# A change to a kernel

A Trainium2 kernel in raw Bass. Each change is traced through the code before it is run; then its result is given, and at the end why.

## The inputs

From the reference program:

~~~python
kernel_name = 'mk_lm_tower_d2_tok_ids512_r4_522131'
~~~

The reference program's inputs, by name, type and shape:

~~~text
x: int32 [64, 256]
L0_tok_weight: float32 [8000, 128]
L0_attn_Wqkv: float32 [384, 128]
L0_attn_temperature: float32 [8, 1, 1]
L0_attn_Wproj: float32 [128, 128]
L0_attn_bproj: float32 [128]
L0_ffn_W_router: float32 [128, 32]
L0_ffn_b_router: float32 [32]
L0_ffn_W_up: float32 [8, 128, 341]
L0_ffn_b_up: float32 [8, 341]
L0_ffn_W_down: float32 [32, 341, 128]
L0_ffn_b_down: float32 [32, 128]
L1_attn_Wq: float32 [128, 1024]
L1_attn_Wk: float32 [128, 1024]
L1_attn_Wv: float32 [128, 1024]
L1_attn_Wo: float32 [1024, 128]
L1_attn_bo: float32 [128]
L1_ffn_gate_w: float32 [128, 8]
L1_ffn_gate_b: float32 [8]
L1_ffn_w1: float32 [8, 128, 256]
L1_ffn_b1: float32 [8, 256]
L1_ffn_w2: float32 [8, 256, 128]
L1_ffn_b2: float32 [8, 128]
~~~

## The kernel

This version passes the check below. Parts that the changes do not touch are left out, as marked.

~~~python
from contextlib import ExitStack
import concourse.bass as bass
from concourse import mybir
F32 = mybir.dt.float32
F16 = mybir.dt.float16
F32R = mybir.dt.float32r
BF16 = mybir.dt.bfloat16
U32 = mybir.dt.uint32
U16 = mybir.dt.uint16
I32 = mybir.dt.int32
ALU = mybir.AluOpType
ACT = mybir.ActivationFunctionType
AX = mybir.AxisListType
P = 128
C = 128
NTOK = 64 * 256
# ... lines 17 to 26 left out
H1 = 8
E1, F1 = 8, 256
BIG = 1e30
UT = P
PORTS = ((0, 13), (13, 21), (21, 26), (26, 32))
NK = len(PORTS)
XR, WR, YR = 11, 6, 4
REGS = [(g1 - g0) * TG * P + UT for g0, g1 in PORTS]
AREAS = [E1 * (r + UT) for r in REGS]
BASES = [sum(AREAS[:k]) for k in range(NK)]
# ... lines 37 to 42 stand in the diff
    return [k for k, (g0, g1) in enumerate(PORTS) if g0 <= g < g1][0]
# ... lines 44 to 51 stand in the diff
            steps.append(unit)
    return steps, at
def first(i):
    return isinstance(i, int) and i == 0
class Steps:
    def __init__(self, eng, sem, base=0):
        self.eng, self.sem, self.base, self.n = eng, sem, base, 0
    def done(self, ins):
        ins.then_inc(self.sem, 1)
        self.n += 1
    def wait(self):
        self.eng.wait_ge(self.sem, self.base + self.n)
def lm_tower(nc, x, L0_tok_weight, L0_attn_Wqkv, L0_attn_temperature, L0_attn_Wproj, L0_attn_bproj,
# ... lines 65 to 67 left out
    with ExitStack() as ctx:
        def sb(name, shape, dt=F32):
            return ctx.enter_context(nc.sbuf_tensor(name, shape, dt))
        def sem(name):
            return ctx.enter_context(nc.semaphore(name))
# ... lines 73 to 79 left out
        spread_rows = nc.dram_tensor("spread_rows", (sum(AREAS), XW), F32).ap()
        bundle = nc.dram_tensor("bundle", (E1, P, WB), F32).ap()
# ... lines 82 to 86 left out
        ident = sb("ident", [P, P])
# ... lines 88 to 106 left out
        ids = sb("ids", [P, NT], U32)
        vo_place = sb("vo_place", [P, 4, 2 * TG * C])
        pr_place = sb("pr_place", [P, 3, 2 * TG * C])
        def group_view(place, k):
            return place[:, k].rearrange("p (q j c) -> p q j c", q=2, j=TG)
        idst = sb("idst", [P, 4, TG], U32)
        xg = vo_place[:, 0:2].rearrange("p k (q j c) -> p (k q) j c", q=2, j=TG)
# ... lines 114 to 119 left out
        xn = group_view(vo_place, 2)
        xT = vo_place[:, 3].rearrange("p (q t) -> p q t", q=2)
        kk = group_view(pr_place, 0)
# ... lines 123 to 126 left out
        oo = group_view(pr_place, 1)
        oT = pr_place[:, 2].rearrange("p (q t) -> p q t", q=2)
# ... lines 129 to 138 left out
        before = sb("before", [P, P])
# ... lines 140 to 142 left out
        half16 = vo_place[:, 0:2].rearrange("p k n -> p (k n)").bitcast(U16)
        thr = sb("thr", [P, 1])
        thrh = sb("thrh", [P, 1])
        thrw = sb("thrw", [P, 2], U32)
# ... lines 147 to 167 left out
        idx = sb("idx", [P, 4, TG], U32)
# ... lines 169 to 193 left out
        vo = vo_place[:].rearrange("p (q j) n -> p q j n", q=2)
# ... lines 195 to 197 left out
        pr_flat = pr_place[:].rearrange("p k n -> p (k n)")
# ... lines 199 to 204 left out
        b1n = sb("b1n", [E1, F1])
# ... lines 206 to 209 left out
        xr4s = [kb[:, o:o + 8 * XW].rearrange("p (k j c) -> p k j c", k=2, j=TG) for o in (0, 1552)]
# ... lines 211 to 216 left out
        topi = sb("topi", [P, TG, 8], U32)
# ... lines 218 to 222 left out
        row0 = sb("row0", [P, NK, E1], I32)
        desti = sb("desti", [P, 2, TG], I32)
        dest = sb("dest", [P, 2, TG])
        nextrow = sb("nextrow", [P, NK, E1])
# ... lines 227 to 229 left out
        pos = sb("pos", [P, 2, TG], U32)
        padrow = sb("padrow", [P, XW])
        ends = sb("ends", [1, NK, E1], U32)
        ui = sb("ui", [P, NK], I32)
        uf = sb("uf", [P, NK])
        row0f = sb("row0f", [P, NK, E1])
        nun = sb("nun", [P, E1])
        nuni = sb("nuni", [P, E1], U32)
        cun = sb("cun", [P, E1])
        past = sb("past", [P, E1])
        ux = sb("ux", [P, 1])
        ur = sb("ur", [P, 1])
        unit_x = sb("unit_x", [P, NK], U32)
        unit_r = sb("unit_r", [P, NK], U32)
        pcf = pc[:].rearrange("p e t -> p (e t)")
        b2s = pcf[:, 3072:4096].rearrange("p (x c) -> p x c", x=E1)
# ... lines 246 to 254 stand in the diff
        with ExitStack() as early:
            def sbe(name, shape):
                return early.enter_context(nc.sbuf_tensor(name, shape, F32))
            wqn = sbe("wqn", [P, H1 * C])
            wkn = sbe("wkn", [P, H1 * C])
            wvn = sbe("wvn", [P, H1 * C])
            won = sbe("won", [P, H1, C])
        wqk_part = [sb(f"wqk_part{k}", [P, H1, C], F32R) for k in range(2)]
        wvo_part = [sb(f"wvo_part{k}", [P, H1, C], F32R) for k in range(2)]
# ... lines 264 to 355 left out
        head_mm = sem("head_mm")
        h3_ready = sem("h3_ready")
        h3_out = [sem(f"h3_out{p}") for p in range(2)]
        NB = NTOK // (2 * P)
        GBANK, VBANK, SBANK, TBANK, OBANK = 0, 2, (3, 4), 5, 1
        S_LAG, N_LAG, T_LAG, O_LAG = 1, 2, 3, 4
        def there(u, count=NB * H1):
# ... lines 363 to 372 left out
        lg4_ready = sem("lg4_ready")
        gap_ready = sem("gap_ready")
        gap_exp = sem("gap_exp")
        mask_ready = sem("mask_ready")
        rank_mm = sem("rank_mm")
        rank_read = sem("rank_read")
        twice = sem("twice")
        pos_ready = sem("pos_ready")
        spread = sem("spread")
        padded = sem("padded")
# ... lines 383 to 388 stand in the diff
        yw_ready = sem("yw_ready")
        upu_mm = sem("upu_mm")
        hTu_ready = sem("hTu_ready")
        yu_ready = sem("yu_ready")
        z_out = [sem(f"z_out{q}") for q in range(YR)]
        z_in = [sem(f"z_in{p}") for p in range(2)]
        res_step = sem("res_step")
        res_ready = sem("res_ready")
        out_done = [sem(f"out_done{p}") for p in range(2)]
        NU = E0 // 4
        NP = NG // 2
        STEPS, STEP_AT = place_steps()
        INSIDE = len(STEP_AT)
# ... lines 402 to 407 stand in the diff
            return bank[7] if c < INSIDE else bank[(7, 5)[(c - INSIDE) % 2]]
        def free_at(c):
            return c if c <= INSIDE else c - 1
        def given(t, q):
            return 16 * len([v for v in range(t) if v % YR == q])
        HALF = NG * P // 2
        HIGH = 14
# ... lines 415 to 421 stand in the diff
        def rounds(eng, one):
            for w in range(2):
                one(0, w)
            for v in range(1, NP // 2 - 1):
                for w in range(2):
                    one(v, w)
            for w in range(2):
                one(NP // 2 - 1, w)
        def within(i):
            return not isinstance(i, int) or 0 <= i < NP
        block = ctx.enter_context(nc.Block())
        @block.sync
        def _(sp):
# ... lines 435 to 450 left out
            def store_rows(g, p):
                sp.wait_ge(p_ready, g + 1)
                sp.dma_start(xrow_g[bass.ds(g, 1)].rearrange("a p j c -> (a p) j c"), xr[:, p]).then_inc(stored_x[p], 16)
            def one(v, w):
# ... lines 455 to 458 left out
                for p in range(2):
                    g = 2 * i + p
                    sp.wait_ge(h1_ready, g + 1)
                    sp.dma_start(hbuf_g[bass.ds(g, 1)].rearrange("a p j c -> (a p) j c"), h1[:, p]).then_inc(stored[p], 16)
# ... lines 463 to 468 left out
            def load_up(u, p):
                sp.dma_start(wup[:, p], L0_ffn_W_up[bass.ds(u, 1)].rearrange("a h f -> (a h) f")).then_inc(wup_in[p], 16)
            def load_down(e, p):
                w = L0_ffn_W_down[bass.ds(e, 1)].rearrange("a f h -> (a f) h")
                sp.dma_start(wdn[:, p, 0:2], w[0:2 * P].rearrange("(k p) h -> p k h", p=P)).then_inc(wdn_in[p], 16)
                sp.dma_start(wdn[0:FCH[2], p, 2], w[2 * P:FF]).then_inc(wdn_in[p], 16)
                sp.dma_start(wdn[FCH[2]:FCH[2] + 1, p, 2], L0_ffn_b_down[bass.ds(e, 1)]).then_inc(wdn_in[p], 16)
# ... lines 476 to 487 left out
            def load_h2(n, p):
                sp.dma_start(hx[:, p], hbuf_b[bass.ds(n, 1)].rearrange("a p j c -> (a p) j c")).then_inc(h2_in[p], 16)
# ... lines 490 to 496 left out
            sp.wait_ge(consts4, 10 + 3 * NK)
            for k in range(NK):
                sp.dma_start(spread_rows[BASES[k] + E1 * REGS[k]:BASES[k] + AREAS[k]].rearrange("(j p) c -> p j c", p=P),
                             padrow[:].unsqueeze(1).to_broadcast([P, E1, XW])).then_inc(w_d2, 16)
            def make_bundle():
                sp.wait_ge(w_d2, 16 * (3 + NK))
                sp.wait_ge(b1_ready, 1)
                place = bundle.rearrange("x p c -> p x c")
                sp.dma_start(place[:, :, 0:F1], w1s).then_inc(bundled, 16)
                sp.dma_start(place[:, :, F1:F1 + 2 * C], w2s).then_inc(bundled, 16)
                sp.dma_start(place[:, :, F1 + 2 * C:F1 + 2 * C + 2], b1T[:]).then_inc(bundled, 16)
                sp.dma_start(place[:, :, F1 + 2 * C + 2:WB], b2s).then_inc(bundled, 16)
            def pad_regions(k):
                g1 = PORTS[k][1]
                sp.wait_ge(table_step, PER_TABLE * k + 1)
                for e in range(E1):
                    end = sp.value_load(ends[0:1, k, e:e + 1], min_val=0, max_val=BASES[k] + E1 * REGS[k] - UT)
                    sp.dma_start(spread_rows[bass.ds(end, UT)], padrow[:]).then_inc(padded, 16)
                sp.wait_ge(bundled, 64)
                sp.wait_ge(padded, 16 * E1 * (k + 1))
# ... lines 517 to 532 stand in the diff
                    sp.dma_start(out_g[bass.ds(c - 2, 1)].rearrange("a p j c -> (a p) j c"), res[:, c % 2]).then_inc(out_done[c % 2], 16)
                if c < NG:
                    k = portion(c)
                    if c == PORTS[k][0]:
                        for q in range(YR):
                            sp.wait_ge(z_out[q], given(UNIT0[k + 1], q))
                        for q in range(2):
                            sp.wait_ge(h3_out[q], 16 * PORTS[k][1])
                    sp.dma_start(zx[:, c % 2], zbuf_g[bass.ds(c, 1)].rearrange("a p j c -> (a p) j c")).then_inc(z_in[c % 2], 16)
                    sp.dma_start(h3x[:, c % 2], h3buf_g[bass.ds(c, 1)].rearrange("a p j c -> (a p) j c")).then_inc(z_in[c % 2], 16)
            def store_h(n):
                sp.wait_ge(h3_ready, n + 1)
                sp.dma_start(h3buf_b[bass.ds(n, 1)].rearrange("a p j c -> (a p) j c"), h3[:, n % 2]).then_inc(h3_out[n % 2], 16)
            for u in range(NB * H1):
                n, h = u // H1, u % H1
                i, p = n // 2, n % 2
                if h == 1 and n + 2 < NB:
# ... lines 550 to 554 left out
                if u == 2 * H1:
                    make_bundle()
                for k in range(NK):
                    if (i, p, h) == (PORTS[k][1] + 1, 1, 4):
                        pad_regions(k)
                if u + 2 in STEP_AT and STEPS[STEP_AT[u + 2]][0] is not None:
                    load_unit(STEPS[STEP_AT[u + 2]][0])
                if u in RESULT_AT:
                    turn_result(RESULT_AT[u])
            store_h(NB - 1)
# ... lines 565 to 572 stand in the diff
                    turn_result(late + 2)
            for c in range(PORTS[NK - 1][0], NG + 2):
                turn_result(c)
            for p in range(2):
                sp.wait_ge(out_done[p], 16 * (NG // 2))
        @block.gpsimd
        def _(pool):
            pool.memset(ident[:], 0.0).then_inc(consts, 1)
            pool.memset(ones[:], 1.0).then_inc(consts, 1)
            pool.memset(head[:], 1.0).then_inc(consts, 1)
            pool.memset(vv[:, :, :, C:C + 1], 1.0).then_inc(consts, 1)
            pool.wait_ge(consts, 4)
            pool.affine_select(out=ident[:], in_=ident[:], compare_op=ALU.not_equal, fill=1.0, base=0,
# ... lines 586 to 611 left out
            pool.memset(padrow[:, C + 1:XW].bitcast(U32), NOWHERE).then_inc(consts4, 1)
            for k in range(NK):
                pool.iota(row0[:, k], pattern=[[REGS[k], E1]], base=BASES[k], channel_multiplier=0).then_inc(consts4, 1)
                pool.iota(ui[:, k:k + 1], pattern=[[0, 1]], base=BASES[k], channel_multiplier=UT).then_inc(consts4, 1)
            pool.wait_ge(consts4, 4 + 2 * NK)
            pool.tensor_copy(which[:], whichi[:]).then_inc(consts4, 1)
            for k in range(NK):
# ... lines 619 to 625 left out
            pool.tensor_copy(identb[:], ident[:]).then_inc(consts4, 1)
            pool.wait_ge(consts4, 12 + 3 * NK)
# ... lines 628 to 630 left out
            def gather(g, w, p):
                q = 2 * w + p
                pool.tensor_copy(idst[:, q], ids[:, bass.ds(TG * g, TG)]).then_inc(idst_ready, 1)
                pool.wait_ge(idst_ready, g + 1)
                pool.nop(nofuse=True)
                for j in range(TG):
                    pool.indirect_dma_start(out=xg[:, q, j], out_offset=None, in_=L0_tok_weight,
                                            in_offset=bass.IndirectOffsetOnAxis(ap=idst[:, q, j:j + 1], axis=0))\
# ... lines 639 to 645 left out
            def keep_probs(g, p):
                pool.wait_ge(p_ready, g + 1)
                pool.nop(nofuse=True)
                pool.tensor_copy(pa[:, bass.ds(g * TG, TG)], pg[:, p]).then_inc(pa_ready, 1)
# ... lines 650 to 670 left out
            def take(e, q):
# ... lines 672 to 674 left out
                for c in range(TG):
                    pool.indirect_dma_start(out=xe[:, p, c], out_offset=None, in_=xrow,
                                            in_offset=bass.IndirectOffsetOnAxis(ap=idx[:, q, c:c + 1], axis=0))\
                        .then_inc(xe_in[p], 16)
            def give(e, p, q):
                pool.wait_ge(ye_ready, e + 1)
                pool.nop(nofuse=True)
                for c in range(TG):
                    pool.indirect_dma_start(out=hbuf, out_offset=bass.IndirectOffsetOnAxis(ap=idx[:, q, c:c + 1], axis=0),
                                            in_=ye[:, p, c], in_offset=None, compute_op=ALU.add).then_inc(added[p], 16)
# ... lines 685 to 710 left out
            def scatter(g, k, j):
# ... lines 712 to 715 left out
                pool.indirect_dma_start(out=spread_rows, out_offset=bass.IndirectOffsetOnAxis(ap=pos[:, k, j:j + 1], axis=0),
                                        in_=xr4s[g % 2][:, k, j], in_offset=None).then_inc(spread, 16)
            def residual(n):
                i, p = n // 2, n % 2
                pool.wait_ge(h2_in[p], 16 * (i + 1))
                if n >= 2:
                    pool.wait_ge(h3_ready, n - 1)
                pool.tensor_tensor(hb[:, p], hx[:, p], bo[:].unsqueeze(1).to_broadcast([P, 2, C]), ALU.add)\
                    .then_inc(hb_ready, 1)
            def give_unit(t):
# ... lines 726 to 732 stand in the diff
                if c >= 2:
                    pool.wait_ge(out_done[c % 2], 16 * (c // 2))
                pool.tensor_tensor(res[:, c % 2], zx[:, c % 2, :, 0:C], zx[:, c % 2, :, C:2 * C], ALU.add).then_inc(res_step, 1)
            def add_residual(c):
                pool.wait_ge(res_step, c + 1)
                pool.tensor_tensor(res[:, c % 2], res[:, c % 2], h3x[:, c % 2], ALU.add).then_inc(res_ready, 1)
            for u in range(NB * H1):
                n, h = u // H1, u % H1
                i, p = n // 2, n % 2
# ... lines 742 to 746 left out
                if u - 2 in STEP_AT and STEPS[STEP_AT[u - 2]][2] is not None:
                    give_unit(STEPS[STEP_AT[u - 2]][2])
# ... lines 749 to 761 left out
            for t in range(UNIT0[NK - 1], UNIT0[NK]):
                give_unit(t)
            for q in range(YR):
                pool.wait_ge(z_out[q], given(UNIT0[NK], q))
        @block.scalar
        def _(act):
            act.wait_ge(consts, 7)
            act.wait_ge(prep_t, 5)
            act.activation(ids[:], bank[0][:, 0:P], ACT.Copy).then_inc(ids_ready, 1)
            act.activation(wqkvT[:], bank[1][:, 0:3 * C], ACT.Copy).then_inc(prep_c, 1)
            act.activation(wprojT[:], bank[2][:, 0:C], ACT.Copy).then_inc(prep_c, 1)
            act.wait_ge(prep_t, 7)
            act.activation(headc[:], bank[3][:, 0:H0], ACT.Copy).then_inc(prep_c, 1)
            act.activation(mtemp[:], bank[4][:, 0:P], ACT.Copy).then_inc(prep_c, 1)
            def normalise(dst, src, a):
                for j in range(TG):
                    ins = act.activation(dst[:, j, 0:C], src[:, j], ACT.Identity, bias=nm[:, a, j:j + 1], scale=rs[:, a, j:j + 1])
# ... lines 779 to 787 left out
            def second_turned(g, p):
                act.wait_ge(x2T_mm, g + 1)
                act.activation(x2T[:, p], bank[4 * p + 3][:, :], ACT.Copy).then_inc(x2T_ready, 1)
# ... lines 791 to 793 left out
            def probs_turned(g, p):
                act.wait_ge(pT_mm, g + 1)
                act.activation(kb[:, bass.ds(g * P, P)], bank[4 * p + 3][:, 0:P], ACT.Copy).then_inc(pT_ready, 1)
            def one(v, w):
                i = 2 * v + w
                g0, r0 = 2 * i, 2 * (i - 1)
                for p in range(2):
                    act.wait_ge(xT_mm, g0 + p + 1)
                    act.activation(xT[:, p], bank[4 * p][:, :], ACT.Copy).then_inc(xT_ready, 1)
                for p in range(2):
                    for m in range(2):
                        b2 = bank[4 * p + 1 + m][:, :].rearrange("p (j n) -> p j n", j=2)
                        act.wait_ge(kv_mm, 2 * (g0 + p) + m + 1)
                        act.activation(kk[:, p, 2 * m:2 * m + 2], b2[:, :, 0:C], ACT.Relu).then_inc(kv_ready, 1)
                        act.activation(vv[:, p, 2 * m:2 * m + 2, 0:C], b2[:, :, C:2 * C], ACT.Copy).then_inc(kv_ready, 1)
# ... lines 809 to 811 left out
                for p in range(2):
                    act.wait_ge(q_mm, g0 + p + 1)
                    act.activation(qT[:, p], bank[4 * p][:, :], ACT.Relu).then_inc(q_ready, 1)
# ... lines 815 to 823 left out
                for p in range(2):
                    act.wait_ge(oT_mm, g0 + p + 1)
                    act.activation(oT[:, p], bank[4 * p + 1][:, :], ACT.Copy).then_inc(oT_ready, 1)
# ... lines 827 to 841 left out
            for k in range(0, 8, 2):
                act.wait_ge(pcT_mm, k + 1)
                act.activation(pc[:, 4 * k:4 * k + 4], bank[k][:, :].rearrange("p (e t) -> p e t", e=4), ACT.Copy).then_inc(pc_ready, 1)
            act.wait_ge(bup_mm, 1)
            act.activation(bupT[:, 0:2], bank[1][:, 0:16].rearrange("p (k u) -> p k u", k=2), ACT.Copy).then_inc(bup_ready, 1)
            act.activation(bupT[0:FCH[2], 2], bank[1][0:FCH[2], 16:24], ACT.Copy).then_inc(bup_ready, 1)
            words = kb[:].bitcast(U16)
            act.wait_ge(pT_ready, NG)
            act.activation(half16[:, HALF:2 * HALF], words[:, 2 * HALF + 1::2], ACT.Copy).then_inc(cnt_act_ready, 1)
            act.wait_ge(cnt_act_ready, 1)
            for b in range(COUNTS - 1):
                act.wait_ge(cand_ready, b + 1)
                act.activation(junk[:, HALF:2 * HALF], half16[:, HALF:2 * HALF], ACT.Sign, bias=candc[:, 0:1], scale=-1.0,
                               accum_out=cnta[:, 0:1]).then_inc(cnt_act_ready, 1)
                h, part = b // 3, b % 3
                if h < H1 and part == 1:
                    act.wait_ge(wT_mm, h + 1)
                    act.activation(wT[:], bank[2][:, 0:3 * C].rearrange("p (k c) -> p k c", k=3), ACT.Copy).then_inc(wT_ready, 1)
                if 1 <= h <= H1 and part == 0:
                    act.wait_ge(fold_mm, h)
                    act.activation(wqk[:, h - 1], bank[3][:, 0:C], ACT.Copy, scale=float(C) ** -0.5).then_inc(fold_ready, 1)
                    act.activation(wvo[:, h - 1], bank[3][:, C:2 * C], ACT.Copy).then_inc(fold_ready, 1)
                if b == 3 * H1 + 1:
                    act.wait_ge(b1_mm, 1)
                    act.activation(b1T[:].rearrange("p x k -> p k x"), bank[2][:, 0:2 * E1].rearrange("p (k x) -> p k x", k=2), ACT.Copy).then_inc(b1_ready, 1)
            act.wait_ge(bup_ready, 2)
            act.wait_ge(consts2, 10)
            def rows_turned(e):
                act.wait_ge(xeT_mm, e + 1)
                act.activation(xeT[:], bank[0][:, :], ACT.Copy).then_inc(xeT_ready, 1)
            def hidden(v, last):
                if not first(v):
                    act.wait_ge(ac_ready, 12 * v)
                act.activation(bupg[:, 0:2], bupT[:, 0:2, bass.ds(v, 1)].rearrange("p k a -> p (k a)"), ACT.Copy).then_inc(bup_ready, 1)
                act.activation(bupg[0:FCH[2], 2:3], bupT[0:FCH[2], 2, bass.ds(v, 1)], ACT.Copy).then_inc(bup_ready, 1)
                act.wait_ge(bup_ready, 4 + 2 * v)
                for q in range(4):
                    e = 4 * v + q
                    for k in range(3):
                        act.wait_ge(up_mm, 3 * e + k + 1)
                        act.activation(ac[0:FCH[k], k], bank[1 + k][0:FCH[k], :], ACT.Silu, bias=bupg[0:FCH[k], k:k + 1])\
# ... lines 883 to 890 left out
            def turned(n, p):
                act.wait_ge(xT3_mm, n + 1)
                act.activation(xT3[:, p], bank[VBANK][:, 0:2 * P], ACT.Copy)
                act.activation(x_part[0][:, p], bank[VBANK][:, 0:2 * P], ACT.Copy).then_inc(xT3_ready, 1)
            def exps(u, h):
# ... lines 896 to 899 left out
                act.activation(pr[:, h % 4, 0:P], s2[:, 0:P], ACT.Exp, bias=nmax[:, h % 4, 0:1],
                               accum_out=rsum[:, h % 4, 0:1])
                act.activation(pr[:, h % 4, P:3 * P], s2[:, P:3 * P], ACT.Exp, bias=nmax[:, h % 4, 1:2],
                               accum_out=rsum[:, h % 4, 1:2]).then_inc(exp_ready, 1)
            act.wait_ge(fold_ready, 2 * H1)
            act.activation(wqk_part[0][:], wqk[:], ACT.Copy).then_inc(part_ready, 1)
            act.activation(wvo_part[0][:], wvo[:], ACT.Copy).then_inc(part_ready, 1)
            turned(0, 0)
            def gates_turned(g):
                act.wait_ge(xT4_mm, g + 1)
                act.activation(xT4, bank[GBANK][:, :], ACT.Copy).then_inc(xT4_ready, 1)
            def gaps(g):
                act.wait_ge(gap_ready, g + 1)
                act.activation(tw[:, 1], gap[:], ACT.Exp).then_inc(gap_exp, 1)
            def unit_step(c):
                x, up, down = STEPS[c]
                act.wait_ge(xy_mm, c + 1)
                if x is not None:
                    act.activation(xTu[:, x % 2], xy_bank(c)[:, 0:P], ACT.Copy).then_inc(xTu_ready, 1)
# ... lines 919 to 931 stand in the diff
                    n = 2 * i + p
                    for h in range(H1):
                        u = H1 * n + h
                        if u - 1 in STEP_AT:
                            unit_step(STEP_AT[u - 1])
                        if (p, h) == (1, 1) and there(i - 1):
                            gates_turned(i - 1)
                        if h % 2 == 0:
                            act.wait_ge(g_mm, 4 * n + h // 2 + 1)
                            act.activation(gT[:, h // 2 % 2], bank[GBANK][:, :], ACT.Copy).then_inc(g_ready, 1)
                        if h < 4:
                            act.wait_ge(vo_mm, 4 * n + h + 1)
                            act.activation(vo[:, p, h % 2, (h // 2) * 512:(h // 2 + 1) * 512], bank[VBANK][:, :], ACT.Copy)\
                                .then_inc(vo_ready, 1)
                        if h == 5 and not (last and p == 1):
                            turned(n + 1, 1 - p)
                        if there(u - S_LAG):
                            exps(u - S_LAG, (h - S_LAG) % H1)
                        if (p, h) == (1, 5) and there(i - 1):
                            gaps(i - 1)
            heads(0, False)
            for i in range(1, NB // 2 - 1):
                heads(i, False)
            heads(NB // 2 - 1, True)
# ... lines 956 to 962 stand in the diff
            dve.wait_ge(w_in, 16 * 7)
            dve.tensor_copy(idrowf[:], idrow[:]).then_inc(prep_c, 1)
            dve.wait_ge(consts, 7)
            dve.tensor_scalar(headt[:], head[:], temp[:, 0:1], None, ALU.mult).then_inc(prep_c, 1)
            def stats(src, a, steps):
                for j in range(TG):
                    steps.done(dve.bn_stats(st[:, a, j], src[:, j]))
                steps.wait()
                dve.nop(nofuse=True)
                for j in range(TG):
# ... lines 973 to 975 left out
            def inv_sqrt(k, steps, v, y, t, h):
# ... lines 977 to 980 left out
                elif k == 1:
                    ins = dve.tensor_scalar(t.bitcast(U32), h.bitcast(U32), 1, None, ALU.logical_shift_right)
                elif k == 2:
                    ins = dve.tensor_scalar(y.bitcast(I32), t.bitcast(I32), -1.0, float(0x5F3759DF), ALU.mult, ALU.add)
                elif k == 3:
                    ins = dve.tensor_scalar(h, h, -0.5, None, ALU.mult)
                elif k % 3 == 1:
                    ins = dve.tensor_tensor(t, y, y, ALU.mult)
                elif k % 3 == 2:
                    ins = dve.tensor_tensor(t, t, h, ALU.mult)
                else:
                    ins = dve.scalar_tensor_tensor(out=y, in0=t, scalar=1.5, in1=y, op0=ALU.add, op1=ALU.mult)
                steps.done(ins)
            def roots(a, b, steps, used):
                if used:
                    dve.wait_ge(xn_ready, used[0])
                    if used[1] is not None:
# ... lines 998 to 1001 left out
                dve.scalar_tensor_tensor(out=nm[:, a:b], in0=mv[:, a:b, :, 0], scalar=-1.0, in1=rs[:, a:b],
                                         op0=ALU.mult, op1=ALU.mult).then_inc(root_ready, 1)
# ... lines 1004 to 1018 left out
            def router_probs(g, p, steps):
# ... lines 1020 to 1027 left out
                dve.tensor_tensor(pg[:, p], lg[:, p], sm[:, p].unsqueeze(2).to_broadcast([P, TG, E0]), ALU.mult)
                dve.tensor_tensor(xr[:, p, :, C:ROW], lg[:, p], sm[:, p].unsqueeze(2).to_broadcast([P, TG, E0]), ALU.mult)\
# ... lines 1030 to 1034 left out
            def one(v, w):
# ... lines 1036 to 1047 left out
                for p in range(2):
                    s4 = bank[4 * p + 1][:, 0:2 * (C + 1)].rearrange("p (b n) -> p b n", b=2)
                    dve.wait_ge(kvs_mm, g0 + p + 1)
                    dve.tensor_tensor(md[:, p, :, 0:C], s4[:, :, 0:C], mtemp[:].unsqueeze(1).to_broadcast([P, 2, C]), ALU.mult)
                    dve.tensor_tensor(md[:, p, :, C:C + H0], headc[:].unsqueeze(1).to_broadcast([P, 2, H0]),
                                      s4[:, :, C:C + 1].to_broadcast([P, 2, H0]), ALU.mult).then_inc(md_ready, 1)
                for p in range(2):
# ... lines 1055 to 1063 left out
                    for m in range(2):
                        for j in range(2):
                            o5 = ob[m][:, j * (C + H0):j * (C + H0) + C].rearrange("p (h d) -> p h d", h=H0)
                            last = dve.tensor_tensor(oo[:, p, 2 * m + j].rearrange("p (h d) -> p h d", h=H0), o5,
                                                     den[:, p, 2 * m + j].unsqueeze(2).to_broadcast([P, H0, D0]), ALU.mult)
# ... lines 1069 to 1104 left out
            dve.tensor_scalar(lanesh[:], lanes[:], -0.5, None, ALU.mult)
# ... lines 1106 to 1112 left out
            def settle(b, bit):
# ... lines 1114 to 1117 left out
                find.done(dve.tensor_scalar(keep[:], bank[0][:, 0:1], need[:, 0:1], bit, ALU.is_ge, ALU.mult))
# ... lines 1119 to 1132 left out
            find.done(dve.tensor_scalar(need[:], bank[0][:, 0:1], -1.0, float(CAP - 4 * HALF), ALU.mult, ALU.add))
            dve.wait_ge(cnt_act_ready, HIGH + 2)
            find.wait()
            find.done(dve.scalar_tensor_tensor(out=half16, in0=half16, scalar=thrh[:, 0:1], in1=words[:, 0::2],
                                               op0=ALU.is_equal, op1=ALU.mult))
# ... lines 1138 to 1150 left out
            find.done(dve.tensor_scalar(quota[:], bank[0][:, 0:1], -1.0, float(CAP), ALU.mult, ALU.add))
            find.wait()
            dve.tensor_scalar(diag[:, 0], ident[0:E0, 0:E0], thrw[0:E0, 0:1].bitcast(F32), None, ALU.mult)
            dve.tensor_scalar(diag[:, 1], ident[0:E0, 0:E0], quota[0:E0, 0:1], None, ALU.mult).then_inc(diag_ready, 1)
# ... lines 1155 to 1159 left out
            def rank(e, n):
                v = pc[:, bass.ds(e, 1)].rearrange("p a t -> p (a t)")
                n.done(dve.tensor_scalar(sel[:, 0], v, tq[:, 0, bass.ds(e, 1)], None, ALU.is_gt))
                n.done(dve.tensor_scalar(sel[:, 1], v, tq[:, 0, bass.ds(e, 1)], None, ALU.is_equal))
                n.wait()
                dve.tensor_tensor_scan(cum[:, 0], ones[:], sel[:, 0], 0.0, ALU.mult, ALU.add)
                dve.tensor_tensor_scan(cum[:, 1], ones[:], sel[:, 1], 0.0, ALU.mult, ALU.add).then_inc(cum_ready, 1)
            def place(e, n):
# ... lines 1168 to 1170 left out
                q = tq[:, 1, bass.ds(e, 1)]
# ... lines 1172 to 1180 left out
                dve.scalar_tensor_tensor(out=oneh[:], in0=slot16[:], scalar=edge[:, 1:2], in1=from0[:],
                                         op0=ALU.is_lt, op1=ALU.mult).then_inc(oneh_ready, 1)
            def number(e, q, n, guard):
# ... lines 1184 to 1194 left out
                if guard is not None:
                    dve.wait_ge(added[q % 2], guard)
                dve.tensor_copy(idx[:, q], cnt4[:]).then_inc(idx_ready, 1)
            def gates(e, p, n, guard):
# ... lines 1199 to 1201 left out
                n.done(dve.tensor_copy(gate[:, p], xe[:, p, :, bass.ds(C + e, 1)].rearrange("p c a -> p (c a)")))
                n.wait()
            def weigh(e, p):
                dve.wait_ge(dn_mm, e + 1)
                dve.tensor_tensor(ye[:, p], bank[4][:, :].rearrange("p (c h) -> p c h", c=TG),
                                  gate[:, p].unsqueeze(2).to_broadcast([P, TG, C]), ALU.mult).then_inc(ye_ready, 1)
# ... lines 1208 to 1251 left out
            def prep_norm(n, p):
# ... lines 1253 to 1255 left out
                for j in range(2):
                    ins = dve.tensor_scalar(xn3[:, j], hx[:, p, j], mv3[:, j, 0:1], r3[:, 0, j:j + 1], ALU.subtract, ALU.mult)
# ... lines 1258 to 1266 left out
            def norm_first(u, h):
                dve.wait_ge(rinv_ready, u + 1)
                dve.tensor_scalar(pr[:, h % 4, 0:P], pr[:, h % 4, 0:P], rinv[:, h % 4, 0:1], None, ALU.mult)
            def norm_rest(u, h):
                dve.tensor_scalar(pr[:, h % 4, P:3 * P], pr[:, h % 4, P:3 * P], rinv[:, h % 4, 1:2], None, ALU.mult)\
                    .then_inc(pr_ready, 1)
            def turn(u, h):
                dve.wait_ge(prT_mm, u + 1)
                if not isinstance(u, int) or u >= 2:
                    dve.wait_ge(head_mm, u - 1)
                dve.tensor_copy(prT[:, h % 2], bank[TBANK][:, 0:3 * P]).then_inc(prT_ready, 1)
            gate_steps = {"per": 0}
            dve.wait_ge(consts4, 10 + 3 * NK)
# ... lines 1280 to 1295 left out
            def gate_norm(g):
# ... lines 1297 to 1300 left out
                for j in range(TG):
                    ins = dve.tensor_scalar(xr4s[g % 2][:, 0, j, 0:C], hh[:, j], mv4[:, j, 0:1], r4[:, 0, j:j + 1], ALU.subtract, ALU.mult)
# ... lines 1303 to 1331 left out
            def gate_weights(g):
# ... lines 1333 to 1336 left out
                n_.done(dve.tensor_copy(xr4[:, :, :, C + 1:XW].bitcast(U32).rearrange("p k j a -> p k (j a)"), dest[:]))
# ... lines 1338 to 1341 left out
                n_.done(dve.tensor_tensor(tw[:, 1], tw[:, 1], tw[:, 0], ALU.mult))
                n_.wait()
                n_.done(dve.tensor_copy(xr4[:, :, :, C:C + 1].rearrange("p k j a -> p k (j a)"), tw[:]))
            def gate_place(g):
# ... lines 1346 to 1351 left out
                for k in range(2):
                    ins = dve.tensor_tensor(posm[:, k], hit[:, k], rk[:], ALU.mult)
# ... lines 1354 to 1373 left out
            def finish(n, q, i, p):
                dve.wait_ge(head_mm, H1 * n + H1)
# ... lines 1376 to 1381 left out
            def table(k, r):
# ... lines 1383 to 1388 left out
                elif r == 1:
                    n_.done(dve.tensor_scalar(nuni[:], nun[:], float(UT - 1), None, ALU.add))
# ... lines 1391 to 1394 left out
                elif r == 4:
                    n_.done(dve.tensor_tensor_scan(cun[:], ones[:, 0:E1], nun[:], 0.0, ALU.mult, ALU.add))
                    n_.done(dve.tensor_scalar(nun[:], nun[:], -float(UT), float(REGS[k]), ALU.mult, ALU.add))
                elif r == 5:
                    n_.done(dve.tensor_scalar(past[:], cun[:], slotc[:, 0:1], None, ALU.is_le, ALU.add, accum_out=ux[:, 0:1]))
                    n_.wait()
                    n_.done(dve.tensor_tensor(past[:], past[:], nun[:], ALU.mult))
                else:
                    n_.done(dve.tensor_scalar(unit_x[:, k:k + 1], ux[:], float(E1 - 1), None, ALU.min))
                    n_.done(dve.tensor_reduce(ur[:], past[:], AX.X, ALU.add))
                    n_.wait()
                    dve.tensor_tensor(unit_r[:, k:k + 1], uf[:, k:k + 1], ur[:], ALU.add).then_inc(table_ready, 1)
                    assert n_.n == PER_TABLE
            def unit_out(c):
                down = STEPS[c][2]
                if down is None:
                    return
                dve.wait_ge(yw_ready, down + 1)
# ... lines 1413 to 1420 stand in the diff
                    n = 2 * i + p
                    for h in range(H1):
                        u = H1 * n + h
                        if h in (1, 2, 3) and not (last and p == 1):
                            root = [prep_root, 5 * (h - 1)]
                        elif p == 0 and h in (5, 6, 7) and there(i - 1):
                            root = [gate_root, 5 * (h - 5)]
                        else:
                            root = [None, 0]
                        def root_step(root=root):
# ... lines 1431 to 1464 left out
                        for k in range(NK):
# ... lines 1466 to 1472 left out
            for i in range(2, NB // 2 - 1):
                slots(i, False)
            slots(NB // 2 - 1, True)
            U = NB * H1
# ... lines 1477 to 1486 left out
            finish(NB - 1, 1, NB // 2, 0)
# ... lines 1488 to 1496 left out
            for r in range(TABLE_PARTS):
                table(NK - 1, r)
# ... lines 1499 to 1507 left out
            for c in range(INSIDE, len(STEPS)):
                unit_out(c)
                for r in range(3):
                    if c - INSIDE == (4, 27, 38)[r] and late + r < PORTS[NK - 1][0]:
                        results(late + r)
            for c in range(PORTS[NK - 1][0], NG):
                results(c)
        @block.tensor
        def _(pe):
# ... lines 1517 to 1519 left out
            pe.transpose(bank[0][:, 0:P], idrowf[:], ident[:]).then_inc(prep_t, 1)
            for k in range(3):
                pe.transpose(bank[1][:, k * P:(k + 1) * P], wqkv_n[:, k], ident[:]).then_inc(prep_t, 1)
            pe.transpose(bank[2][:, 0:P], wproj_n[:], ident[:]).then_inc(prep_t, 1)
            pe.transpose(bank[3][:, 0:H0], head[:], ident[0:H0, 0:H0]).then_inc(prep_t, 1)
            pe.matmul(bank[4][:, 0:P], headt[:], head[:], start=True, stop=True).then_inc(prep_t, 1)
            pe.wait_ge(prep_c, 6)
            def second_turn(g, p):
# ... lines 1528 to 1530 left out
                for j in range(TG):
                    ins = pe.transpose(bank[4 * p + 3][:, j * P:(j + 1) * P], xr[:, p, j, 0:C], ident[:])
# ... lines 1533 to 1539 left out
            def turn_probs(g, p):
                pe.wait_ge(p_ready, g + 1)
                pe.transpose(bank[4 * p + 3][:, 0:P], pg[:, p].rearrange("p j e -> p (j e)"), ident[:]).then_inc(pT_mm, 1)
            def one(v, w):
                i = 2 * v + w
                g0, r0 = 2 * i, 2 * (i - 1)
                for p in range(2):
                    pe.wait_ge(xn_ready, g0 + p + 1)
                    for j in range(TG):
                        ins = pe.transpose(bank[4 * p][:, j * P:(j + 1) * P], xn[:, p, j], ident[:])
# ... lines 1550 to 1584 left out
                for p in range(2):
                    pe.wait_ge(o_ready, g0 + p + 1)
                    for j in range(TG):
                        ins = pe.transpose(bank[4 * p + 1][:, j * P:(j + 1) * P], oo[:, p, j], ident[:])
# ... lines 1589 to 1606 left out
            for k in range(8):
                for j in range(4):
                    ins = pe.transpose(bank[k][:, j * P:(j + 1) * P], pa[:, :, 4 * k + j], ident[:])
# ... lines 1610 to 1612 left out
            for k in range(3):
                ins = pe.transpose(bank[1][0:FCH[k], 8 * k:8 * k + 8], bup_n[:, k * P:k * P + FCH[k]], ident[0:8, 0:8])
# ... lines 1615 to 1626 left out
            for b in range(COUNTS):
                count(b)
                h, part = b // 3, b % 3
                if h < H1 and part == 0:
                    if h > 0:
                        pe.wait_ge(wT_ready, h)
                    for k, w in enumerate((wqn, wkn, wvn)):
                        ins = pe.transpose(bank[2][:, k * C:(k + 1) * C], w[:, h * C:(h + 1) * C], ident[:])
# ... lines 1635 to 1641 left out
                if b == 3 * H1:
                    pe.wait_ge(wT_ready, H1)
                    for k in range(2):
                        ins = pe.transpose(bank[2][:, k * E1:(k + 1) * E1], b1n[:, k * P:(k + 1) * P], ident[0:E1, 0:E1])
# ... lines 1646 to 1664 left out
            def turn_rows(e, p, guard):
                pe.wait_ge(xe_in[p], guard)
                for c in range(TG):
                    ins = pe.transpose(bank[0][:, c * P:(c + 1) * P], xe[:, p, c, 0:C], ident[:])
# ... lines 1669 to 1699 left out
            pe.wait_ge(consts4, 13 + 3 * NK)
# ... lines 1701 to 1703 left out
            def turned(n):
# ... lines 1705 to 1707 left out
                for j in range(2):
                    ins = pe.transpose(bank[VBANK][:, j * P:(j + 1) * P], xn3[:, j], ident[:])
# ... lines 1710 to 1721 left out
            def turns(u, h):
# ... lines 1723 to 1725 left out
                for k in range(3):
                    ins = pe.transpose(bank[TBANK][:, k * P:(k + 1) * P], pr[:, h % 4, k * P:(k + 1) * P], ident[:])
                ins.then_inc(prT_mm, 1)
            def sums(u, h, p, n):
# ... lines 1730 to 1734 left out
                        pe.wait_ge(h3_ready, n)
                v0, v1 = (vo[:, p, j, h * C:(h + 1) * C] for j in range(2))
                pe.matmul(o[:, 0:P], prT[:, h % 2, 0:P], v0, start=(h == 0), stop=False, skip_group_check=True)
                pe.matmul(o[:, P:2 * P], prT[:, h % 2, P:2 * P], v0, start=False, stop=False, skip_group_check=True)
                pe.matmul(o[:, P:2 * P], prT[:, h % 2, 2 * P:3 * P], v1, start=False, stop=(h == H1 - 1),
                          skip_group_check=True).then_inc(head_mm, 1)
            def unit_step(c):
                x, up, down = STEPS[c]
                if upto(free_at(c), 0):
                    pe.wait_ge(xTu_ready, upto(free_at(c), 0))
# ... lines 1745 to 1756 stand in the diff
                    pe.wait_ge(xTu_ready, up + 1)
# ... lines 1758 to 1764 stand in the diff
                for p in range(2):
                    n = 2 * i + p
                    for h in range(H1):
                        u = H1 * n + h
                        if h == 0:
                            pe.wait_ge(parts_split, n + 3)
                        if (p, h) == (1, 1) and there(i - 1):
                            pe.wait_ge(g_ready, 4 * n + 1)
                            gate_turn(i - 1)
# ... lines 1774 to 1809 left out
            def gate_turn(g):
                pe.wait_ge(xn4_ready, g + 1)
                for j in range(TG):
                    ins = pe.transpose(bank[GBANK][:, j * P:(j + 1) * P], xr4s[g % 2][:, 0, j, 0:C], ident[:])
# ... lines 1814 to 1831 left out
            for i in range(2, NB // 2 - 1):
                slots(i, False)
            slots(NB // 2 - 1, True)
            U = NB * H1
            scores(U - 1, H1 - 1, 1, NB - 1)
            turns(U - 3, H1 - 3)
            sums(U - 4, H1 - 4, 1, NB - 1)
            turns(U - 2, H1 - 2)
            sums(U - 3, H1 - 3, 1, NB - 1)
            turns(U - 1, H1 - 1)
            sums(U - 2, H1 - 2, 1, NB - 1)
            sums(U - 1, H1 - 1, 1, NB - 1)
# ... lines 1844 to 1849 left out
            pe.wait_ge(h3_ready, NB)
            for c in range(INSIDE, len(STEPS)):
# ... lines 1852 to 1871 left out
~~~

## The check

Each version is built for the chip and then run in the instruction-level simulator with its race detector on. The run must end, and the outputs must be finite and agree with the reference within bounds. A version can fail by a data race, a semaphore race, a deadlock, NaN or inf, wrong values, a read of memory that it has not written, or a refusal by the build. The simulator fills memory that was never written with NaN and refuses most reads of bytes that still belong to an earlier tile.

## Change 1, to the kernel above

~~~diff
--- before.py
+++ after.py
@@ -37,6 +37,8 @@
 NUNS = [2 * TG * (g1 - g0) + E1 for g0, g1 in PORTS]
 UNIT0 = [sum(NUNS[:k]) for k in range(NK + 1)]
 WB = F1 + 2 * C + 2 + C
+LAGS = (0, 1, 3)
+END0, ER = UNIT0[NK - 1], 12
 XW = C + 2
 NOWHERE = 1 << 20
 def portion(g):
@@ -44,8 +46,8 @@
 def place_steps():
     steps, at = [], {}
     for k, (g0, g1) in enumerate(PORTS):
-        for r in range(NUNS[k] + 2):
-            unit = [UNIT0[k] + r - d if 0 <= r - d < NUNS[k] else None for d in range(3)]
+        for r in range(NUNS[k] + LAGS[2]):
+            unit = [UNIT0[k] + r - d if 0 <= r - d < NUNS[k] else None for d in LAGS]
             slot = (g1 + 2) * 2 * H1 + r
             if slot < NTOK // (2 * P) * H1:
                 at[slot] = len(steps)
@@ -246,9 +248,19 @@
         xu = kb[:, 2592:2592 + XR * XW].rearrange("p (u c) -> p u c", u=XR)
         wu = pa[:].rearrange("p j e -> p (j e)")[:, 0:WR * WB].rearrange("p (u c) -> p u c", u=WR)
         xTu = pcf[:, 0:256].rearrange("p (u t) -> p u t", u=2)
-        hTu = pcf[:, 256:768].rearrange("p (u k t) -> p u k t", u=2, k=2)
-        yw = pcf[:, 768:1024].rearrange("p (u c) -> p u c", u=2)
-        yu = pcf[:, 1024:1536].rearrange("p (u c) -> p u c", u=YR)
+        hTu = pcf[:, 256:1024].rearrange("p (u k t) -> p u k t", u=3, k=2)
+        yw = pcf[:, 1024:1280].rearrange("p (u c) -> p u c", u=2)
+        yu = pcf[:, 1280:1792].rearrange("p (u c) -> p u c", u=YR)
+        vof = vo_place[:].rearrange("p k n -> p (k n)")
+        xu_end = pr_place[:].rearrange("p k n -> p (k n)")[:, 0:ER * XW].rearrange("p (u c) -> p u c", u=ER)
+        wu_end = vof[:, 0:6 * WB].rearrange("p (u c) -> p u c", u=6)
+        def xu_at(t):
+            return xu[:, t % XR] if t < END0 else xu_end[:, (t - END0) % ER]
+        def wu_at(t):
+            if t < END0:
+                return wu[:, t % WR]
+            q = (t - END0) % ER
+            return wu[:, q] if q < WR else wu_end[:, q - WR]
         zx = junk[:].bitcast(F32).rearrange("p (q j c) -> p q j c", q=2, j=TG)
         h3x = pcf[:, 2048:3072].rearrange("p (q j c) -> p q j c", q=2, j=TG)
         res = pcf[:, 3072:4096].rearrange("p (q j c) -> p q j c", q=2, j=TG)
@@ -383,6 +395,10 @@
         table_step = sem("table_step")
         table_ready = sem("table_ready")
         xu_in = [sem(f"xu_in{q}") for q in range(WR)]
+        end_in = xu_in + [sem(f"end_in{q}") for q in range(WR, ER)]
+        def end_there(j):
+            q = j % ER
+            return 32 * (j // ER + 1 + (len(range(q, END0, WR)) if q < WR else 0))
         xy_mm = sem("xy_mm")
         xTu_ready = sem("xTu_ready")
         bundled = sem("bundled")
@@ -402,6 +418,8 @@
         PER_TABLE = 11
         def upto(c, d):
             return sum(st[d] is not None for st in STEPS[:max(c, 0)])
+        def portion_of(t):
+            return [k for k in range(NK) if UNIT0[k] <= t < UNIT0[k + 1]][0]
         def xy_bank(c):
             return bank[6] if c < INSIDE else bank[(6, 1)[(c - INSIDE) % 2]]
         def up_bank(c):
@@ -415,7 +433,7 @@
         COUNTS = HIGH + 1 + 16 + 1
         RESULT_AT = {}
         for k, (g0, g1) in enumerate(PORTS):
-            ended = (g1 + 2) * 2 * H1 + NUNS[k] + 2 + 6
+            ended = (g1 + 2) * 2 * H1 + NUNS[k] + LAGS[2] + 5
             for g in range(g0, g1):
                 if ended + 4 * (g - g0) + 3 < NB * H1:
                     RESULT_AT[ended + 4 * (g - g0)] = g
@@ -517,16 +535,25 @@
                 sp.wait_ge(spread, 128 * g1)
                 sp.wait_ge(table_ready, k + 1)
             def load_unit(t):
-                k = [k for k in range(NK) if UNIT0[k] <= t < UNIT0[k + 1]][0]
+                k = portion_of(t)
                 j = t - UNIT0[k]
                 if t >= WR:
                     sp.wait_ge(yu_ready, t - WR + 1)
                 if t >= XR:
                     sp.wait_ge(z_out[(t - XR) % YR], given(t - XR + 1, (t - XR) % YR))
                 r = sp.value_load(unit_r[j:j + 1, k:k + 1], min_val=0, max_val=BASES[k] + AREAS[k] - UT)
-                sp.dma_start(xu[:, t % XR], spread_rows[bass.ds(r, UT)]).then_inc(xu_in[t % WR], 16)
+                sp.dma_start(xu_at(t), spread_rows[bass.ds(r, UT)]).then_inc(xu_in[t % WR], 16)
                 e = sp.value_load(unit_x[j:j + 1, k:k + 1], min_val=0, max_val=E1 - 1)
-                sp.dma_start(wu[:, t % WR], bundle[bass.ds(e, 1)].rearrange("a p c -> (a p) c")).then_inc(xu_in[t % WR], 16)
+                sp.dma_start(wu_at(t), bundle[bass.ds(e, 1)].rearrange("a p c -> (a p) c")).then_inc(xu_in[t % WR], 16)
+            def load_end(t):
+                j = t - END0
+                if j >= ER:
+                    sp.wait_ge(z_out[(t - ER) % YR], given(t - ER + 1, (t - ER) % YR))
+                r = sp.value_load(unit_r[j:j + 1, NK - 1:NK], min_val=0, max_val=BASES[NK - 1] + AREAS[NK - 1] - UT)
+                sp.dma_start(xu_at(t), spread_rows[bass.ds(r, UT)]).then_inc(end_in[j % ER], 16)
+                if j >= WR and j % 2 == 0:
+                    e = sp.value_load(unit_x[j:j + 1, NK - 1:NK], min_val=0, max_val=E1 - 1)
+                    sp.dma_start(wu_at(t), bundle[bass.ds(e, 1)].rearrange("a p c -> (a p) c")).then_inc(end_in[j % ER], 16)
             def turn_result(c):
                 if c >= 2:
                     sp.wait_ge(res_ready, c - 1)
@@ -565,8 +592,10 @@
             late = len(RESULT_AT)
             turn_result(late)
             pad_regions(NK - 1)
+            sp.wait_ge(yu_ready, END0)
+            sp.wait_ge(head_mm, NB * H1)
             for t in range(UNIT0[NK - 1], UNIT0[NK]):
-                load_unit(t)
+                load_end(t)
                 if t - UNIT0[NK - 1] == 2 * XR and late + 1 < PORTS[NK - 1][0]:
                     turn_result(late + 1)
                 if t - UNIT0[NK - 1] == 3 * XR and late + 2 < PORTS[NK - 1][0]:
@@ -726,7 +755,7 @@
                 pool.wait_ge(yu_ready, t + 1)
                 pool.nop(nofuse=True)
                 pool.indirect_dma_start(out=zbuf, out_offset=bass.IndirectOffsetOnAxis(
-                    ap=xu[:, t % XR, C + 1:XW].bitcast(U32), axis=0), in_=yu[:, t % YR], in_offset=None,
+                    ap=xu_at(t)[:, C + 1:XW].bitcast(U32), axis=0), in_=yu[:, t % YR], in_offset=None,
                     bounds_check=2 * NTOK - 1, oob_is_err=False).then_inc(z_out[t % YR], 16)
             def add_rows(c):
                 pool.wait_ge(z_in[c % 2], 32 * (c // 2 + 1))
@@ -919,13 +948,13 @@
                 if down is not None:
                     if down >= 2:
                         act.wait_ge(yu_ready, down - 1)
-                    act.activation(yw[:, down % 2], xy_bank(c)[:, P:2 * P], ACT.Copy, scale=xu[:, down % XR, C:C + 1])\
+                    act.activation(yw[:, down % 2], xy_bank(c)[:, P:2 * P], ACT.Copy, scale=xu_at(down)[:, C:C + 1])\
                         .then_inc(yw_ready, 1)
                 if up is not None:
                     act.wait_ge(upu_mm, up + 1)
                     for k in range(2):
-                        ins = act.activation(hTu[:, up % 2, k], up_bank(c)[:, k * P:(k + 1) * P], ACT.Relu,
-                                             bias=wu[:, up % WR, F1 + 2 * C + k:F1 + 2 * C + k + 1])
+                        ins = act.activation(hTu[:, up % 3, k], up_bank(c)[:, k * P:(k + 1) * P], ACT.Relu,
+                                             bias=wu_at(up)[:, F1 + 2 * C + k:F1 + 2 * C + k + 1])
                     ins.then_inc(hTu_ready, 1)
             def heads(i, last):
                 for p in range(2):
@@ -956,7 +985,23 @@
             exps(NB * H1 - 1, H1 - 1)
             gates_turned(NG - 1)
             gaps(NG - 1)
+            def load_weights(t):
+                j = t - END0
+                if j >= ER:
+                    act.wait_ge(yu_ready, t - ER + 1)
+                e = act.value_load(unit_x[j:j + 1, NK - 1:NK], min_val=0, max_val=E1 - 1)
+                act.dma_start(wu_at(t), bundle[bass.ds(e, 1)].rearrange("a p c -> (a p) c")).then_inc(end_in[j % ER], 16)
+            act.wait_ge(table_ready, NK)
+            act.wait_ge(yu_ready, END0)
+            for j in range(WR):
+                load_weights(END0 + j)
+            act.wait_ge(head_mm, NB * H1)
             for c in range(INSIDE, len(STEPS)):
+                x = STEPS[c][0]
+                if x is not None:
+                    ahead = x + WR - 1
+                    if (ahead - END0) % 2 and ahead - END0 >= WR and ahead < UNIT0[NK]:
+                        load_weights(ahead)
                 unit_step(c)
         @block.vector
         def _(dve):
@@ -1413,8 +1458,8 @@
                 if down >= YR:
                     dve.wait_ge(z_out[down % YR], 16 * (down // YR))
                 dve.nop(nofuse=True)
-                dve.scalar_tensor_tensor(out=yu[:, down % YR], in0=wu[:, down % WR, F1 + 2 * C + 2:WB],
-                                         scalar=xu[:, down % XR, C:C + 1], in1=yw[:, down % 2], op0=ALU.mult, op1=ALU.add)\
+                dve.scalar_tensor_tensor(out=yu[:, down % YR], in0=wu_at(down)[:, F1 + 2 * C + 2:WB],
+                                         scalar=xu_at(down)[:, C:C + 1], in1=yw[:, down % 2], op0=ALU.mult, op1=ALU.add)\
                     .then_inc(yu_ready, 1)
             def slots(i, last):
                 for p in range(2):
@@ -1745,12 +1790,15 @@
                 if upto(free_at(c), 2):
                     pe.wait_ge(yw_ready, upto(free_at(c), 2))
                 if x is not None:
-                    pe.wait_ge(xu_in[x % WR], 32 * (x // WR + 1))
-                    ins = pe.transpose(xy_bank(c)[:, 0:P], xu[:, x % XR, 0:C], ident[:])
+                    if x < END0:
+                        pe.wait_ge(xu_in[x % WR], 32 * (x // WR + 1))
+                    else:
+                        pe.wait_ge(end_in[(x - END0) % ER], end_there(x - END0))
+                    ins = pe.transpose(xy_bank(c)[:, 0:P], xu_at(x)[:, 0:C], ident[:])
                 if down is not None:
                     pe.wait_ge(hTu_ready, down + 1)
                     for k in range(2):
-                        ins = pe.matmul(xy_bank(c)[:, P:2 * P], hTu[:, down % 2, k], wu[:, down % WR, F1 + k * C:F1 + (k + 1) * C],
+                        ins = pe.matmul(xy_bank(c)[:, P:2 * P], hTu[:, down % 3, k], wu_at(down)[:, F1 + k * C:F1 + (k + 1) * C],
                                         start=(k == 0), stop=(k == 1))
                 ins.then_inc(xy_mm, 1)
                 if up is not None:
@@ -1758,7 +1806,7 @@
                     if upto(free_at(c), 1):
                         pe.wait_ge(hTu_ready, upto(free_at(c), 1))
                     for k in range(2):
-                        ins = pe.matmul(up_bank(c)[:, k * P:(k + 1) * P], wu[:, up % WR, k * P:(k + 1) * P], xTu[:, up % 2],
+                        ins = pe.matmul(up_bank(c)[:, k * P:(k + 1) * P], wu_at(up)[:, k * P:(k + 1) * P], xTu[:, up % 2],
                                         start=True, stop=True)
                     ins.then_inc(upu_mm, 1)
             def slots(i, last):
~~~

### Trace

1. Hunks in order.
 - Constants: `LAGS = (0, 1, 3)`, `END0`, `ER = 12`. `place_steps` uses three more steps than units, not two.
 - Views: `hTu` grows to 3 slots (pcf 256:1024), `yw` moves to 1024:1280, `yu` to 1280:1792. New `xu_end` lies in `pr_place`, `wu_end` in `vo_place`; selectors `xu_at`, `wu_at`.
 - Semaphores: `end_in` is the six `xu_in` plus six new ones; `end_there` gives the wait value. `portion_of` is added; `ended` is rewritten.
 - sync: `load_unit` goes through the selectors; new `load_end`, with waits on `yu_ready` and `head_mm` before the tail loop.
 - gpsimd: offsets from `xu_at(t)`.
 - scalar: `hTu[:, up % 3]`, new `load_weights` DMAs in the tail.
 - vector and tensor: selectors; the tensor wait splits at END0.

2. Numbers. A group is TG*P = 512 tokens (TG = 4), so NG = 32, NB = 64, and there are 512 slots. NUNS = 112, 72, 48, 56; UNIT0 = 0, 112, 184, 232, 288; END0 = 232. Steps per portion are 115, 75, 51, 59, starting at slots 240, 368, 448, 544. The first three end at 354, 442, 498, so none overlaps and all stay below 512. INSIDE = 241 and the tail has steps 241 to 299. `ended` was NUNS+2+6 and is now NUNS+3+5: the same number. RESULT_AT holds 13 + 8 + 2 = 23 entries, so `late` = 23.

3. Does any step lack an instruction for `ins.then_inc(xy_mm, 1)`? The last portion gives r=0: (0,-,-); r=2: (2,1,-); r=3: (3,2,0); r=56: (-,55,53); r=58: (-,-,55). Every step has an x or a down, so `ins` is always fresh.

4. Is `hTu` overwritten while still read? Unit m goes up at r=m+1 and down at r=m+3. The scalar engine writes slot m%3 for unit m+3 at r=m+4, after `act.wait_ge(upu_mm, up + 1)`. The tensor engine issued the down matmul of m one step earlier, and the Trainium skill's TensorE page states that matmuls start and complete in program order. At r=m+3 the write is for m+2, another slot. `xTu` keeps its lag of one and `yw` still waits `yu_ready >= down - 1`. No overlap.

5. Are the moved pcf views disjoint? 1024+2*128 = 1280 and 1280+4*128 = 1792, below `h3x` at 2048. Columns 1536:1792 are new for `yu`. `b2s` sits at 3072:4096 and is read only by the bundle DMA. Whether a left-out view uses 1536:1792 cannot be told from these lines; no other printed `pcf` view does.

6. Do the new views fit? `xu_end`: 12*130 = 1560 of 3072 columns. WB = 642, so `wu_end` is 6*642 = 3852 of 4096. Both parents are already allocated, so SBUF does not grow.

7. Does the tail load hit live attention data? `vo` covers all of `vo_place` and is read by `sums`; `pr` feeds the transposes before those sums. Both writers of these regions wait first: `sp.wait_ge(head_mm, NB * H1)` and `act.wait_ge(head_mm, NB * H1)`, value 512, reached by the last sum. The normalisations and turns precede that sum. Views of `pr_flat` on left-out lines may also touch columns near 1536:1560; gate work is over, since `pad_regions(NK - 1)` waits `spread` 128*32 and `table_ready` 4.

8. Are the first six weight loads safe before the head_mm wait? They go to `wu[:, 0..5]` in pa, not to `wu_end`. `act.wait_ge(yu_ready, END0)` means the vector engine has finished unit 231, after its tensor and scalar reads. `unit_x` is covered by `table_ready`: the `n_.wait()` after its write precedes that increment. `bundle` was waited for by sync (`bundled, 64`) before the loads that produced those units, so the chain reaches the scalar queue.

9. Is every weight loaded exactly once? The scalar engine loads j=0..5, then odd j = jx+5: jx=2 gives 7, jx=4 gives 9, jx=50 gives 55; jx=52 would be 57 and is refused by `ahead < UNIT0[NK]`. Sync loads even j from 6 to 54. Together these are all 56. Slot choice agrees on both sides through `wu_at`: j=7 is `wu_end` 1, j=12 is `wu` 0.

10. Semaphore values. Before the tail, `xu_in[q]` received 32 per unit: 39 units for q<4, 38 for q=4,5. `end_there(0)` = 32*(0+1+39) = 1280, equal to 1248 plus two DMAs. `end_there(12)` = 1312; `end_there(6)` = 32; `end_there(18)` = 64. Can an increment of j+12 fill the wait for j? The sync DMAs of j+12 wait for `z_out` of unit j, and the scalar DMA waits `yu_ready` of unit j; both lie after the tensor wait on j. Only the full 32 meets each wait, as the Trainium skill's DMA page requires when engines finish separately.

11. Slot reuse at j=12, t=244. `given(233, 0)` = 16*59, which includes unit 232's scatter, so the pool read of the offsets, the scalar scale, the vector operands and the transpose are done. Unit 236, the next on `z_out[0]`, cannot post earlier: the vector engine waits `z_out[0] >= 16*59` before its `yu`. For odd j=13 the scalar wait on `yu_ready` of unit j=1 covers the up and down matmuls, bias and b2 reads.

12. Deadlock? At tail step jx the scalar engine waits, for j=jx+5>=12, on unit jx-7. It has already produced `yw` for jx-4, so the vector engine and pool can finish jx-7. The tensor engine at jx needs weights issued five steps before. Sync at j waits on the scatter of j-12. `turn_result(24)` after load 22 waits `res_ready` 23, the earlier results; `turn_result(25)` after load 33 waits result 23, issued by the vector engine at tail step 4. Inside, sync at slot(t)-2 waits unit t-6, whose down is at slot(t)-3 and needs only earlier loads. The chain ends each time.

13. Banks in the tail: xy alternates 6 and 1, and `free_at(c) = c-1` demands the copies of step c-2, the last user of that bank. `h3_ready` NB frees bank 1. The later down moves its use of `hTu` and of the `wu` and `xu` slots.

14. Operands: DMAs issued from the scalar queue are HWDGE, SBUF to DRAM, plain fp32 copies. Reading a register there follows the same table wait. No PSUM is involved and `bitcast(U32)` acts on an fp32 view as before.

15. Weighing. No printed line leaves an access open. The riskiest new access is the tail DMA into `pr_place` and `vo_place`, closed by the two `head_mm` waits; next is the shared `xu_in` reuse, closed by the counts of step 10. What remains is left-out views of pcf 1536:1792 and `pr_flat`. The forecast is that the version passes.

Verdict before the run: it passes the check (chance of passing: 81 in 100).

### Result

The version passed the check. It also gave the right result on a Trainium2 chip.

## Why change 1 passed

A near version deadlocked:

~~~text
DeadlockException: Deadlock detected!
simulate(): machine quiescent with 6 timeline(s) still parked — deadlock:
  Core 0: DVE waits for an instruction of its own.
  Core 0: DVE is stuck at I-37593 (TensorTensor, kernel.py:1551): res_step (Sem251) is 26 and must be >= 27. DVE I-37596 (TensorTensor, kernel.py:1549) would add 1, but comes 2 instructions after this wait, on the same engine; 4 more instructions would add to it.
  Core 0: PE is stuck at I-55165 (EventSemaphore, just after kernel.py:1801): barrier_Pool_Activation_PE_DVE_SP_release (Sem97) is 0 and must be >= 1. PL I-55172 (EventSemaphore) would add 4, but comes 1 instruction after I-55171, where PL is stuck.
[cut]
~~~

From that version to this one:

~~~diff
--- before.py
+++ after.py
@@ -434,5 +434,5 @@
         RESULT_AT = {}
         for k, (g0, g1) in enumerate(PORTS):
-            ended = (g1 + 2) * 2 * H1 + NUNS[k] + LAGS[2] + 6
+            ended = (g1 + 2) * 2 * H1 + NUNS[k] + LAGS[2] + 5
             for g in range(g0, g1):
                 if ended + 4 * (g - g0) + 3 < NB * H1:
~~~

The easiest thing to break is a count that the new lag could have moved. The rule comes from the code: the tail handles only `late`, `late + 1` and `late + 2`, then starts at `PORTS[NK - 1][0]` = 26, on both sync and vector. So `late = len(RESULT_AT)` must be at least 23.

`ended` for the third portion is 28*16 + 48 + 3 + 5 = 504. With `+ 3 < NB * H1`, groups 21 and 22 give 507 and 511, both below 512. The entries are 13 + 8 + 2 = 23, and the tail covers 23, 24 and 25.

With `+ 6`, the values become 508 and 512. Group 22 drops out, `late` is 22, the tail covers 22, 23 and 24, and group 25 is never handled.

The message fits: 25 groups (0 to 24) plus the first add for group 26 make `res_step` 26, while group 26 needs 27, the `c + 1` rule that `add_residual` prints. The next adder, I-37596, comes after the wait I-37593 on the same engine. The body of the vector engine's `results` is left out, so that pairing is likely. PE's barrier wait is secondary.

The old constant was 2 + 6 = 8, and `LAGS[2] + 5` keeps it. The chip run was right for this version; no chip run of the near version is shown.

The trace in hindsight. The forecast was right. Step 2 decided it: "RESULT_AT holds 13 + 8 + 2 = 23 entries, so `late` = 23", and `ended` keeps its number. Step 12 followed results 23 to 25 but never tested that three tail results must end just below 26, the point where the near version failed.

Step 14 is false: the scalar queue's DMAs are called "SBUF to DRAM". `bundle` is an `nc.dram_tensor` and is the source, so they go DRAM to SBUF.

Steps 5 and 7 rested on left-out views of `pcf` 1536:1792 and `pr_flat`. The pass shows no clash that the simulator's checks caught there.

To carry over. When a pipeline lag changes and a schedule table's length sets where a fixed-length tail starts, recount the entries near the cutoff and check that table plus tail meet the next range with no index missing.
